# A change to a kernel

A Trainium2 kernel in raw Bass. Each change is traced through the code before it is run; then its result is given, and at the end why.

## The inputs

The reference program's inputs, by name, type and shape:

~~~text
x: float32 [12500, 64]
src: int32 [212500]
dst: int32 [212500]
edge_type_4: int32 [212500]
edge_weight: float32 [212500]
L0_gnn_W: float32 [4, 64, 64]
L0_gnn_b: float32 [4, 64]
L0_gnn_w_ih: float32 [192, 64]
L0_gnn_w_hh: float32 [192, 64]
L0_gnn_b_ih: float32 [192]
L0_gnn_b_hh: float32 [192]
L1_gnn_W1a: float32 [64, 128]
L1_gnn_b1a: float32 [128]
L1_gnn_W1b: float32 [128, 128]
L1_gnn_b1b: float32 [128]
L1_gnn_W2a: float32 [128, 128]
L1_gnn_b2a: float32 [128]
L1_gnn_W2b: float32 [128, 64]
L1_gnn_b2b: float32 [64]
L2_gnn_W: float32 [64, 64]
L2_gnn_b: float32 [64]
L2_gnn_gamma: float32 [64]
L2_gnn_beta: float32 [64]
L3_gnn_W_self: float32 [64, 64]
L3_gnn_b_self: float32 [64]
L3_gnn_W_neigh: float32 [64, 64]
L3_gnn_b_neigh: float32 [64]
~~~

## The kernel

This version passes the check below. Parts that the changes do not touch are left out, as marked.

~~~python
import concourse.bass as bass
from concourse import mybir
from contextlib import ExitStack
N = 12500
H = 64
E = 212500
K = 4
HID = 128
P = 128
NT = -(-N // P)
NP = NT * P
LAST = N - (NT - 1) * P
# ... lines 13 to 36 left out
G_TILES = 6
GROUPS = -(-NT // G_TILES)
SLOTS = 5
NS = 96
# ... lines 41 to 46 left out
WC = 18
# ... lines 48 to 52 left out
CHUNK = NS // G_TILES
PAIRS = CHUNK // 2
AHEAD_G = 8
GSTEPS = GROUPS * G_TILES
# ... lines 57 to 63 left out
P_GIN1, P_GIN2A, P_GIN2B, P_GCN, P_SAGE = 4, 5, 6, 7, 8
NPASS = 9
AGG = 256
EBATCH = ECOLS
KEY0 = 2 * NP
EXTRA = K * H + K
def build(nc, x, src, dst, edge_type, edge_weight, g_W, g_b, g_w_ih, g_w_hh, g_b_ih, g_b_hh,
# ... lines 71 to 75 left out
    ds = bass.ds
# ... lines 77 to 84 left out
    def sb(name, shape, dt):
        return top.enter_context(nc.sbuf_tensor(name, shape, dt))
# ... lines 87 to 89 left out
    hs = sb("hs", [P, NT, H], fp32)
    rows_now = sb("rows_now", [P, NT, 3 * H], bf16)
    WORK = 66048
    work = sb("work", [P, WORK // 4], fp32)
    class Carver:
        def __init__(self, base, size):
            self.views = {fp32: base, bf16: base.bitcast(bf16), i32: base.bitcast(i32), fp8: base.bitcast(fp8),
                          i16: base.bitcast(i16)}
            self.at, self.size = 0, size
        def take(self, n, dt):
            size = {bf16: 2, i16: 2, fp8: 1}.get(dt, 4)
            self.at = -(-self.at // 32) * 32
            a = self.at // size
            self.at += n * size
            assert self.at <= self.size, (self.at, self.size)
            return self.views[dt][:, a:a + n]
# ... lines 106 to 117 left out
    left_ws = [c.take(8 * LB, bf16).rearrange("p (a g) -> p a g", a=4) for _ in range(2)]
    lrec = [c.take(LB * 8, fp32).rearrange("p (g f) -> p g f", f=8) for _ in range(6)]
    squares = work[:, 0:NT * H]
    c = Carver(hs_flat, 4 * NT * H)
    doh_three = [c.take(3 * GB * P, bf16) for _ in range(2)]
    c = Carver(hs_flat, 4 * NT * H)
    src_l, dst_l, type_l = [c.take(ECOLS, i32) for _ in range(3)]
# ... lines 125 to 129 left out
    c = Carver(work[:, :], WORK)
    w_l, dst_f, key_f = [c.take(ECOLS, fp32) for _ in range(3)]
    below = key_f
    open_rows = c.take(ECOLS, fp32)
    lane_row, last_flags = c.take(P, fp32), c.take(NT + 1, fp32)
    QC = ECOLS // 4
    rec_stage = [c.take(QC * REC, fp32).rearrange("p (n f) -> p n f", f=REC) for _ in range(2)]
    c = Carver(rows_flat.bitcast(fp32), 6 * NT * H)
    zero_words = c.take(NSLOT * 8 // P // 8, fp32)
    pad_recs = c.take(WC * REC, fp32).rearrange("p (n f) -> p n f", f=REC)
    s_i, lo_i, dt_i, dl_i, sb_i = [c.take(QC, i32) for _ in range(5)]
    below96, cls_f, pos_a, pos_b, w_rest = [c.take(QC, fp32) for _ in range(5)]
    w_bf = [c.take(QC, bf16) for _ in range(2)]
    c = Carver(work[:, :], WORK)
    lo_all = c.take(G_TILES * TILE_SLOTS, bf16)
    oh_all = c.take(NS * P, fp8).rearrange("p (s q) -> p s q", q=P)
    oh_all_words = oh_all.rearrange("p s q -> p (s q)").bitcast(bf16)
    group_recs = c.take(G_TILES * GB * 8, fp32)
    group_lo = c.take(G_TILES * GB, bf16)
    win = [[c.take(WC * REC, fp32).rearrange("p (n f) -> p n f", f=REC) for _ in range(2)] for _ in range(2)]
    hot_b = c.take(WC * NCLS, bf16)
    before = c.take(NCLS, bf16), c.take(NCLS, bf16)
    key_i = c.take(4 * WC, i16).rearrange("p (t n o) -> p t n o", t=2, o=2)
    same = c.take(2 * WC * WC, bf16).rearrange("p (t n m) -> p t n m", t=2, m=WC)
    earlier = c.take(WC * WC, bf16).rearrange("p (o n m) -> p o n m", o=1, m=WC)
    here, key, rank, ahead, left, left_sum, pos, spare_pos = [
        c.take(2 * WC, fp32).rearrange("p (t n) -> p t n", t=2) for _ in range(8)]
    row_total = c.take(4, bf16)
    span_f = c.take(NT, fp32)[0:1, :]
    left_base = c.take(2, fp32)
    addr = [c.take(2 * WC, i32).rearrange("p (t n) -> p t n", t=2) for _ in range(2)]
    XC = 14
# ... lines 162 to 167 stand in the diff
    n_tmp = sb("n_tmp", [P, NT], fp32)
    tile_col = sb("tile_col", [P, 2], fp32)
    grid_col = sb("grid_col", [P, 2], fp32)
# ... lines 171 to 173 left out
    dl_all = sb("dl_all", [P, GROUPS * G_TILES, 2 * GB], bf16)
    lane_col = sb("lane_col", [P, 1], fp32)
    lane1_col = sb("lane1_col", [P, 1], fp32)
    bound_row = sb("bound_row", [P, NT + 1], fp32)
    bounds_col = sb("bounds_col", [P, 1], fp32)
# ... lines 179 to 189 stand in the diff
    row_i = sb("row_i", [P, 1], i32)
    start_f = sb("start_f", [P, 1], fp32)
    start_i = sb("start_i", [1, NT + 1], i32)
# ... lines 193 to 195 left out
    full_row = sb("full_row", [1, GROUPS * G_TILES], fp32)
    any_full = sb("any_full", [1, 1], i32)
    group_full = sb("group_full", [1, GROUPS], i32)
    full_lo = sb("full_lo", [1, NT], i32)
    full_hi = sb("full_hi", [1, NT], i32)
# ... lines 201 to 209 stand in the diff
    match_w = sb("match_w", [P, 4], fp32)
    edge_i = sb("edge_i", [P, 4], i32)
    edge_f = sb("edge_f", [P, 4], fp32)
# ... lines 213 to 243 left out
    row = sb("row", [P, HID], fp32)
    y = sb("y", [P, H], fp32)
    o = sb("o", [P, H], fp32)
# ... lines 247 to 253 stand in the diff
    rstd = sb("rstd", [P, 1], fp32)
    mean_all = sb("mean_all", [P, H], fp32)
    var_all = sb("var_all", [P, H], fp32)
    ln_sum = n_tmp
    ln_rstd = sb("ln_rstd", [P, NT], fp32)
    ps_agg = [top.enter_context(nc.psum_tensor(f"ps_agg{i}", [P, 1024], fp32)) for i in range(2)]
# ... lines 260 to 262 left out
    ps_mean = ps_agg[0][:, 512:512 + H]
# ... lines 264 to 318 left out
    rows_loaded = [sem(f"rows_loaded{i}") for i in range(7)]
# ... lines 320 to 329 left out
    tile_summed = sem("tile_summed")
# ... lines 331 to 345 left out
    stored = [sem(f"stored{i}") for i in range(3)]
# ... lines 347 to 391 left out
    SCATTERS = 2 * WC
    QTR = [slice(a * QC, (a + 1) * QC) for a in range(4)]
    CREDIT_T = 4
    STORE_KEPT = 16
    stores_of = {0: 1, 1: 1, 2: 1, 3: 1, P_GIN1: 2, P_GIN2B: 1, P_SAGE: 1}
    def lo_before(p):
        return NT * len([q for q in stores_of if q < p])
    def rows_before(p):
        return NT * len([q for q in (0, 1, 2, 3, P_GIN2B) if q < p])
    def stored_before(p, d3):
        return STORE_KEPT + sum(16 * n * len(range(d3, NT, 3)) for q, n in stores_of.items() if q < p)
    class At:
        def __init__(self, p, jj, i=0):
            self.p, self.jj, self.i = p, jj, i
            self.base = NT * p + jj
            self.gbase = GSTEPS * p + AHEAD_G + jj
        def d(self, more=0):
            return self.i * 6 + (self.jj + more)
        def tiles(self, more=0):
            return self.i * 6 + (self.base + more)
        def slot3(self, more=0):
            return (self.base + more) % 3
        def uses3(self, more=0):
            return self.i * 2 + (self.base + more) // 3
        def slot6(self, more=0):
            return (self.base + more) % 6
        def uses6(self, more=0):
            return self.i + (self.base + more) // 6
        def half(self, more=0):
            return (self.base + more) % 2
        def kept(self):
            return self.jj % 3
        def kept_uses(self):
# ... lines 425 to 430 stand in the diff
        def steps(self, more=0):
            return self.i * 6 + (self.n + more)
        def pairs(self, more=0):
            return self.i * (6 * PAIRS) + (self.n * PAIRS + more)
        def buf(self, more=0):
            return (self.n + more) % 3
        def uses(self, more=0):
            return self.i * 2 + (self.n + more) // 3
        def raw(self):
            return self.n % 2
        def raw_uses(self):
            return self.i * 3 + self.n // 2
        def chunk(self, more=0):
            return (self.n + more) % G_TILES
        def group(self, more=0):
            return self.i + (self.n + more) % GSTEPS // G_TILES
        def early(self):
            return isinstance(self.i, int) and self.n < 2
# ... lines 449 to 455 stand in the diff
        return NT if p > P_GIN1 else 0
    LOOPS = 15
    LONG = 5
    STRETCH = 6 * LONG
    def long_loop(engine, p, first, one):
        for jj in range(first, NT):
            one(At(p, jj))
    def by_six(engine, p, one, checks):
        checks(At(p, 1))
        for jj in range(1, 7):
            one(At(p, jj))
        with engine.Fori(1, LOOPS) as i:
            checks(At(p, 1, i))
# ... lines 469 to 479 stand in the diff
    def table_of(p):
        return table[p].ap()
    def rows_of(p):
        return table[p].ap().rearrange("(p s) f -> p s f", p=P)
    @block.sync
    def _(sp):
        def load_x():
            sp.dma_start(xs[:, 0:NT - 1, :], x[0:(NT - 1) * P, :].rearrange("(d p) f -> p d f", p=P)
                         ).then_inc(x_loaded, 16)
            sp.dma_start(xs[0:LAST, NT - 1, :], x[(NT - 1) * P:N, :]).then_inc(x_loaded, 16)
# ... lines 490 to 501 left out
        sp.dma_start(edge_recs.ap()[EPAD:EPAD + WIN, :].rearrange("(p n) f -> p n f", n=WC), pad_recs
# ... lines 503 to 513 left out
        def load_windows(q, par):
            for t in range(2):
                at = sp.value_load(start_i[0:1, ds(q * 2 + t, 1)], min_val=0, max_val=E)
                sp.dma_start(win[par][t], edge_recs.ap()[ds(at, WIN), :].rearrange("(p n) f -> p n f", n=WC)
                             ).then_inc(win_loaded[par], 16)
        def load_group(g):
            sp.wait_ge(lo_made, g)
            sp.sem_inc(sp_ran, 1)
            sp.dma_start(group_recs[0:ROWS, :].rearrange("p (j n) -> p j n", j=G_TILES),
                         slots.ap()[ds(g * (G_TILES * TILE_SLOTS), G_TILES * TILE_SLOTS), :]
                         .rearrange("(j p n) f -> p j (n f)", j=G_TILES, n=GB)).then_inc(recs_back, 16)
# ... lines 525 to 556 left out
        store_hot(GROUPS - 2)
        load_group(GROUPS - 1)
        spread_lo(GROUPS - 1)
        store_hot(GROUPS - 1)
        sp.wait_ge(src_hot_stored, 16 * GROUPS)
# ... lines 562 to 565 left out
        def load_oh(s):
            sp.dma_start(oh_words[s.buf()], src_onehots.ap()[ds(s.group() * P, P),
                                                             s.chunk() * CHUNK * P // 2:(s.chunk() + 1) * CHUNK * P // 2]
                         ).then_inc(oh_landed[s.buf()], 16)
        def load_weights(at, more):
            n = (at.jj + more) % 3
            sp.dma_start(grec[n][0:ROWS], slots.ap()[ds(at.d(more) * TILE_SLOTS, TILE_SLOTS), :]
                         .rearrange("(p n) f -> p n f", n=GB)).then_inc(grec_landed[n], 16)
        def load_recs(at, more):
            sp.dma_start(lrec[at.slot6(more)], slots.ap()[ds(at.d(more) * LEFT + POOL0, LEFT), :]
                         .rearrange("(p n) f -> p n f", n=LB)).then_inc(lrec_landed[at.slot6(more)], 16)
        def load_msgs(at, more):
            j, g = (at.jj + more) % G_TILES, at.i + (at.jj + more) // G_TILES
            if j == 0:
                for b in range(2):
                    sp.wait_ge(raw_written[b], at.i * 48 + (51 * at.p + 3 * ((at.jj + more) // G_TILES) + 3) * 16)
                    sp.sem_inc(sp_ran, 1)
            sp.dma_start(msgs[at.slot3(more)][0:ROWS].rearrange("p k b f -> p k (b f)"),
                         bounce.ap()[ds(g * ROWS + j * K * SLOTS, K * SLOTS), :]
                         .rearrange("(k u) (i f) -> (u i) k f", k=K, f=RUN)).then_inc(msgs_landed[at.slot3(more)], 16)
        def store_rows(at):
            p = at.p
            if p not in stores_of:
                return
            sp.wait_ge(lo_part_made, at.i * 6 + lo_before(p) + at.jj + 1)
            sp.sem_inc(sp_ran, 1)
            if p == P_SAGE:
                to = out[at.jj * P:N, :] if at.last() else out[ds(at.d() * P, P), :]
                sp.dma_start(to, out_rows[0:LAST if at.last() else P, at.kept(), :]).then_inc(stored[at.kept()], 16)
                return
# ... lines 596 to 601 stand in the diff
            known = isinstance(at.i, int)
            if at.p == P_SAGE and not (known and at.jj + 1 >= NT):
# ... lines 604 to 638 stand in the diff
                load_oh(Step(s.n + 2))
                if a == G_TILES:
                    load_msgs(at, 0)
            one_tile(At(p, 0))
# ... lines 643 to 650 stand in the diff
        for p in range(NPASS):
            one_pass(p)
        for x3 in range(3):
            sp.wait_ge(stored[x3], stored_before(NPASS, x3))
    @block.gpsimd
    def _(pool):
# ... lines 657 to 673 left out
        g.iota(lane_row, pattern=[[1, P]], base=0, **any_type)
        g.iota(bound_row[:, :], pattern=[[P, NT + 1]], base=0, **any_type)
        g.iota(lane_col[:, :], pattern=[[0, 1]], base=0, channel_multiplier=1, allow_small_or_imprecise_dtypes=True)
        g.iota(lane1_col[:, :], pattern=[[0, 1]], base=1, channel_multiplier=1, allow_small_or_imprecise_dtypes=True)
        g.iota(bounds_col[:, :], pattern=[[0, 1]], base=0, channel_multiplier=P, allow_small_or_imprecise_dtypes=True)
        for a in range(2):
            g.iota(dump_at[a][:, :, :], pattern=[[WC * P, 2], [P, WC]], base=DUMP + a * 2 * WC * P, channel_multiplier=1,
# ... lines 681 to 689 left out
        g.memset(mean_f[:, :], 1.0 / N)
# ... lines 691 to 717 left out
        def one_tile(at):
            pool.wait_ge(lrec_landed[at.slot6()], at.uses6(6) * 16)
            pool.sem_inc(pool_ran, 1)
            pool.wait_ge(tile_summed, at.tiles(CREDIT_T - 2))
# ... lines 722 to 731 left out
        for p in range(NPASS):
            if p == P_SAGE:
                rest_of = squares.rearrange("p (d f) -> p d f", f=H)
                pool.wait_ge(bn_scale, 1)
                for a in range(NCH):
                    hc = hs[:, a * CH:(a + 1) * CH, :]
                    g.tensor_tensor(hc, hc, bn_gamma[:, :].rearrange("p (o f) -> p o f", o=1)
                                    .to_broadcast([P, CH, H]), ALU.mult).then_inc(ch_scaled, 1)
# ... lines 740 to 752 left out
            else:
                for x3 in range(3):
                    pool.wait_ge(stored[x3], stored_before(p, x3))
# ... lines 756 to 759 left out
    def _(pe):
        mm, turn = nc.tensor.matmul, nc.tensor.transpose
# ... lines 762 to 769 left out
        mm(ps_pair[1][0:NT + 1, 0:1], last_flags, ones_f[:, 0:1], start=True, stop=True).then_inc(row_counted, 1)
# ... lines 771 to 789 left out
        mm(ps_pair[0][0:K, 0:3 * H], bias_k[:, :], ihT[:, :], start=True, stop=True).then_inc(products_made, 1)
        pe.wait_ge(products_copied, 1)
        pe.wait_ge(edges_kept, 3)
        def rank_pair(q):
# ... lines 794 to 800 left out
            mm(ps_gate[:, 2:6], ones_b[:, :], row_total, start=True, stop=True).then_inc(base_summed, 1)
# ... lines 802 to 806 left out
        def general_sums(at):
# ... lines 808 to 817 left out
            with pe.If(0 < full):
                pe.wait_ge(pair_copied, step_of(at).pairs() if has_step(at) else GSTEPS * PAIRS * (p + 1))
                pe.sem_inc(pe_ran, 1)
                with pe.Fori(0, tiles_in_group(at)) as j:
                    lo = pe.value_load(full_lo[0:1, ds(g * G_TILES + j, 1)], min_val=0, max_val=EBATCH)
                    hi = pe.value_load(full_hi[0:1, ds(g * G_TILES + j, 1)], min_val=0, max_val=EBATCH)
                    with pe.If(lo < hi):
                        clear(True)
                        with pe.Fori(lo, hi):
                            pe.reg_add(answers, answers, 1)
                            pe.wait_ge(general_dve, answers)
                            mm(ps_pair[1][:, 0:P], spread, eye_bf[:, :], start=True, stop=True).then_inc(general_pe, 1)
# ... lines 830 to 851 left out
        def pair(s, m):
            bank = ps_pair[m % 2]
            if m == 0:
                pe.wait_ge(oh_landed[s.buf()], s.uses(3) * 16)
                pe.sem_inc(pe_ran, 1)
            if not (s.early() and s.n == 0 and m < 2):
                pe.wait_ge(pair_copied, s.pairs(m - 1))
                pe.sem_inc(pe_ran, 1)
            for a in range(2):
                last = mm(bank[:, a * 3 * H:(a + 1) * 3 * H], oh[s.buf()][:, 2 * m + a, :],
                          rows_now[:, s.chunk() * CHUNK + 2 * m + a, :], start=a == 0, stop=a == 1)
            last.then_inc(pair_summed, 1)
# ... lines 864 to 881 left out
        def left_over_batch(at, b):
# ... lines 883 to 903 left out
            if end:
                last.then_inc(tile_summed, 1)
        def turn_sums(at):
            p = at.p
            pe.wait_ge(sum_taken, at.tiles(1))
            if p in (P_GIN1, P_GIN2B):
                before = NT * (0 if p == P_GIN1 else 1) + at.jj
                if not (isinstance(at.i, int) and before == 0):
# ... lines 912 to 916 left out
            elif p == P_GIN2A:
                return
            elif p == P_GIN2B:
                turn(ps_turn[:, 0:P], state[at.half()][:, :], eye[:, :])
                last = turn(ps_turn[:, P:2 * P], agg_sb[:, 0:P], eye[:, :])
            elif p == P_SAGE:
# ... lines 923 to 927 left out
        def first_product(at):
# ... lines 929 to 932 left out
            if p < P_GIN1:
                mm(ps_gate[:, 0:4 * H], turned[0:H + 1 + K, 2 * P:3 * P], state_w[:, :], start=True, stop=False)
                mm(ps_gate[:, 0:3 * H], turned[:, 0:P], typed_v[0][:, :], start=False, stop=False)
                last = mm(ps_gate[:, 0:3 * H], turned[:, P:2 * P], typed_v[1][:, :], start=False, stop=True)
            elif p == P_GIN1:
                last = mm(ps_gate[:, 0:P], g1a[:, :], turned[0:H, 0:P], start=True, stop=True)
            elif p == P_GIN2B:
                mm(ps_gate[:, 0:P], g2a[0][:, :], turned[0:H, 0:P], start=True, stop=False)
                last = mm(ps_gate[:, 0:P], g2a[1][:, :], turned[0:H, P:2 * P], start=False, stop=True)
            elif p == P_GCN:
                last = mm(ps_gate[:, 0:H], turned[0:H, 0:P], conv_w[:, :], start=True, stop=True)
            else:
                mm(ps_gate[:, 0:H], turned[0:H, 0:P], selfT[:, :], start=True, stop=False)
                mm(ps_gate[:, 0:H], ones_f[0:1, :], sage_row, start=False, stop=False)
                last = mm(ps_gate[:, 0:H], turned[0:H, P:2 * P], neighT[:, :], start=False, stop=True)
            last.then_inc(gate_summed, 1)
        def second_product(at):
# ... lines 950 to 957 stand in the diff
            if p not in (P_GIN1, P_GIN2B):
                return
            n, w, bias = (HID, g1b, g1b_row) if p == P_GIN1 else (H, g2b, g2b_row)
            pe.wait_ge(hid_copied, at.i * 6 + mlps(p) + at.jj + 1)
            mm(ps_turn[:, 2 * P:2 * P + n], hidT[:, :], w[:, :], start=True, stop=False)
            mm(ps_turn[:, 2 * P:2 * P + n], ones_f[0:1, :], bias, start=False, stop=True).then_inc(mlp_summed, 1)
        def one_tile(at):
# ... lines 965 to 970 stand in the diff
            sum_pair(0)
            grid(at, 0, 4)
            sum_pair(1)
            grid(at, 4, 8)
            if prev is not None:
# ... lines 976 to 980 left out
            if prev is not None:
# ... lines 982 to 990 left out
            if prev is not None:
                second_product(prev)
            left_over_batch(at, 4)
        pe.sem_inc(tile_summed, CREDIT_T)
        for p in range(NPASS):
            if p == P_SAGE:
                cols, part = CH * H, CH * H // 2
                for a in range(NCH):
                    pe.wait_ge(bn_squared, a + 1)
                    for k in range(2):
                        last = mm(ps_gate[:, 0:part], mean_f[:, :],
                                  squares[:, a * cols + k * part:a * cols + (k + 1) * part],
# ... lines 1003 to 1009 stand in the diff
                    pair(Step(GSTEPS * p + a), m)
            if p == P_GCN:
                mm(ps_mean, zeros_b[:, :], rows_now[:, 0, 0:H], start=True, stop=False)
            one_tile(At(p, 0))
            full = pe.value_load(any_full[0:1, 0:1], min_val=0, max_val=1)
            with pe.If(full < 1):
                long_loop(pe, p, 1, one_tile)
# ... lines 1017 to 1024 stand in the diff
        a_ = nc.scalar.activation
        act.wait_ge(pads_set, 2)
# ... lines 1027 to 1034 left out
        for n in range(NT // XC):
            at = slice(n * XC, (n + 1) * XC)
            a_(rows_now[:, at, 0:H], xs[:, at, :], ACT.Copy).then_inc(x_high, 1)
        def x_middle(n):
            at = slice(n * XC, (n + 1) * XC)
            act.wait_ge(x_rest, n + 1)
            a_(rows_now[:, at, H:2 * H], x_left[n % 2], ACT.Copy).then_inc(x_mid, 1)
# ... lines 1042 to 1050 left out
        act.dma_start(rows_of(0), rows_now[:, :, :]).then_inc(first_stored, 16)
# ... lines 1052 to 1054 left out
        def copy_pair(s, m):
            if m == 0 and not s.early():
                act.wait_ge(raw_written[s.raw()], s.raw_uses() * 16)
            act.wait_ge(pair_summed, s.pairs(m + 1))
            a_(raw[s.raw()][0:ROWS, m // 2, 2 * (m % 2):2 * (m % 2) + 2, 0:3 * H],
               ps_pair[m % 2][0:ROWS, 0:6 * H].rearrange("p (b f) -> p b f", b=2), ACT.Copy).then_inc(pair_copied, 1)
        def move_out(s):
            act.wait_ge(pair_copied, s.pairs(PAIRS))
            act.sem_inc(act_ran, 1)
            act.dma_start(bounce.ap()[ds(s.group() * ROWS, ROWS), s.chunk() * SB * RUN:(s.chunk() + 1) * SB * RUN],
                          raw[s.raw()][0:ROWS].rearrange("p i b f -> p (i b f)")).then_inc(raw_written[s.raw()], 16)
# ... lines 1066 to 1077 left out
        def after_first(at):
# ... lines 1079 to 1086 left out
            elif p == P_GCN:
                act.wait_ge(o_biased, at.d(1))
                a_(hs[:, ds(at.d(), 1), :].rearrange("p o f -> p (o f)"), o[:, :], ACT.Relu).then_inc(relu_made, 1)
# ... lines 1090 to 1109 left out
        def high(at):
# ... lines 1111 to 1113 left out
            to, frm, _ = parts(at)
# ... lines 1115 to 1118 left out
            act.wait_ge(stored[at.kept()], at.i * (32 * stores_of[p]) + stored_before(p, at.kept())
                        + 16 * stores_of[p] * (at.jj // 3))
            a_(to[:, :, 0:H], frm, ACT.Copy).then_inc(hi_made, 1)
        def middle(at):
# ... lines 1123 to 1125 left out
            to, _, frm = parts(at)
            act.wait_ge(rest_made, at.i * 6 + lo_before(p) + at.jj + 1)
            a_(to[:, :, H:2 * H], frm, ACT.Copy).then_inc(mid_made, 1)
        def one_tile(at):
# ... lines 1130 to 1145 left out
            if prev is not None:
# ... lines 1147 to 1149 left out
            if older is not None and normed:
                middle(older)
            if prev is not None:
# ... lines 1153 to 1155 left out
            if s is not None:
                move_out(s)
            if prev is not None:
                (root if normed else high)(prev)
        act.wait_ge(ones_set, 1)
        for p in range(NPASS):
# ... lines 1162 to 1164 left out
            if p == P_SAGE:
                sq_of = squares.rearrange("p (d f) -> p d f", f=H)
                for n in range(NCH):
                    at = slice(n * CH, (n + 1) * CH)
                    act.wait_ge(bn_centred, n + 1)
                    a_(sq_of[:, at, :], hs[:, at, :], ACT.Square).then_inc(bn_squared, 1)
                act.wait_ge(bn_var_copied, 1)
                a_(var_all[:, :], var_all[:, :], ACT.Sqrt, bias=epsilon[:, :]).then_inc(bn_std, 1)
                for n in range(NCH + 2):
                    if n < NCH:
                        at = slice(n * CH, (n + 1) * CH)
                        act.wait_ge(ch_centred, n + 1)
                        a_(sq_of[:, at, :], hs[:, at, :], ACT.Square).then_inc(ch_squared, 1)
                    if 1 <= n <= NCH:
# ... lines 1179 to 1182 left out
                        act.wait_ge(ch_done, n)
                        a_(rows_now[:, at, 0:H], xs[:, at, :], ACT.Copy).then_inc(ch_hi, 1)
                    if n >= 2:
# ... lines 1186 to 1201 stand in the diff
            if normed:
                root(end)
            high(end)
            middle(end)
    @block.vector
    def _(dve):
        v = nc.vector
        dve.wait_ge(pool_consts, 1)
# ... lines 1210 to 1219 stand in the diff
        v.tensor_scalar(last_flags, bound_row[:, :], dst_f[:, ECOLS - 1:ECOLS], None, ALU.is_gt
                        ).then_inc(flags_made, 1)
        def record_part(n):
# ... lines 1223 to 1234 left out
            v.scalar_tensor_tensor(out=word(IDX).bitcast(i32), in0=lo_i, scalar=float(NT), in1=s_i, op0=ALU.mult,
# ... lines 1236 to 1241 left out
            v.scalar_tensor_tensor(out=cls_f, in0=type_l[:, at], scalar=float(NS), in1=s_i, op0=ALU.mult, op1=ALU.add)
            v.tensor_scalar(word(PEN), s_i, float(NS), 1000.0, ALU.is_ge, ALU.mult)
            v.tensor_copy(word(DT), dt_i)
            dve.drain()
            v.scalar_tensor_tensor(out=word(2), in0=type_l[:, at], scalar=float(P), in1=word(DL), op0=ALU.mult,
                                   op1=ALU.add)
            v.tensor_tensor(w_rest, w_l[:, at], word(W0), ALU.subtract)
            v.scalar_tensor_tensor(out=pos_a, in0=sb_i, scalar=-0.75, in1=s_i, op0=ALU.mult, op1=ALU.add)
            v.scalar_tensor_tensor(out=word(CLS), in0=cls_f, scalar=1.0, in1=below96, op0=ALU.add, op1=ALU.mult)
# ... lines 1251 to 1255 left out
            v.tensor_scalar(word(GPOS), pos_b, float(SB), None, ALU.mult)
# ... lines 1257 to 1281 left out
        v.scalar_tensor_tensor(out=start_f[0:NT + 1, :], in0=row_f[0:NT + 1, :], scalar=float(ECOLS),
                               in1=start_f[0:NT + 1, :], op0=ALU.mult, op1=ALU.add).then_inc(start_made, 1)
# ... lines 1284 to 1304 left out
        def x_rest_of(n):
# ... lines 1306 to 1308 left out
            v.tensor_tensor(x_left[n % 2], xs[:, at, :], rows_now[:, at, 0:H], ALU.subtract).then_inc(x_rest, 1)
# ... lines 1310 to 1314 left out
        def rank_pair(q, uses, par):
# ... lines 1316 to 1326 left out
            for t in range(2):
                v.tensor_tensor(hot[t].rearrange("p n (h o) -> p n h o", o=2),
# ... lines 1329 to 1331 left out
                                .to_broadcast([P, WC, NCLS // 2, 2]), ALU.is_equal).then_inc(hot_made[t], 1)
# ... lines 1333 to 1400 left out
            v.tensor_tensor(addr[par], pos, dump_at[par][:, :, :], ALU.add).then_inc(addr_made, 1)
            dve.drain()
        def lo_of(g):
            dve.wait_ge(recs_back, g * 16 + 16)
            v.tensor_copy(group_lo[0:ROWS, :], group_recs[0:ROWS, :].rearrange("p (n f) -> p n f", f=8)[:, :, LO])
            v.tensor_copy(dl_all[0:ROWS, ds(g * G_TILES, G_TILES), :].rearrange("p j (n o) -> p (j n) o", o=2),
                          group_recs[0:ROWS, :].rearrange("p (n f) -> p n f", f=8)[:, :, DL:DL + 1]
                          .to_broadcast([ROWS, G_TILES * GB, 2])).then_inc(lo_made, 1)
        def src_hot(g, first):
# ... lines 1410 to 1413 left out
            lo_tiles = lo_all.rearrange("p (j u i n) -> p j u i n", j=G_TILES, u=SLOTS, i=NI)
            oh_tiles = oh_all[:, :, 0:ROWS].rearrange("p (i b) (j n u) -> p i b j n u", b=SB, j=G_TILES, n=K)
            for j in range(G_TILES):
# ... lines 1417 to 1421 left out
        def windows(i, u, known):
            rank_pair(i * 6 + u, i * 3 + (u // 2 + 1), u % 2)
            if u % 3 == 1 and not (known and 6 * i + u < 4):
                lo_of(i * 2 + (u // 3 - 1))
            if u % 3 == 2 and not (known and 6 * i + u < 5):
                src_hot(i * 2 + (u // 3 - 1), known and 6 * i + u == 5)
# ... lines 1428 to 1430 left out
        columns = iota512[:, 0:WC]
        v.tensor_tensor(earlier[:, 0, :, :], columns.rearrange("p (n o) -> p n o", o=1).to_broadcast([P, WC, WC]),
                        columns.rearrange("p (o n) -> p o n", o=1).to_broadcast([P, WC, WC]), ALU.is_gt)
# ... lines 1434 to 1444 left out
        for g in (GROUPS - 2, GROUPS - 1):
            lo_of(g)
            src_hot(g, False)
        dve.drain()
        v.tensor_tensor(span_f, full_hi[:, :], full_lo[:, :], ALU.subtract)
# ... lines 1450 to 1455 stand in the diff
        v.tensor_reduce(out=any_full[:, :], in_=full_row[:, :], axis=AX.X, op=ALU.max).then_inc(full_known, 1)
        dve.wait_ge(setup_done, 1)
        questions = dve.alloc_register("questions")
        dve.reg_mov(questions, 0)
        def tile(t, at):
            return t[:, ds(at.d(), 1), :].rearrange("p o f -> p (o f)")
# ... lines 1462 to 1469 left out
        def make_grid(at, more):
            to = halves(doh_one[at.half(more)][0:ROWS], GB)
            last = v.tensor_tensor(to, numbers(ROWS, GB),
                                   spread(dl_all[0:ROWS, ds(at.d(more), 1), :].rearrange("p o n -> p (o n)"), ROWS, GB),
                                   ALU.is_equal)
            if at.p == P_SAGE:
# ... lines 1476 to 1480 left out
                for a in range(3):
                    last = v.tensor_tensor(halves(doh_three[at.half(more)][0:ROWS, a * GB * P:(a + 1) * GB * P], GB), to,
                                           spread(ws[:, a, :], ROWS, GB), ALU.mult)
            last.then_inc(doh_made, 1)
        def make_left(at, more):
# ... lines 1486 to 1493 left out
            weights = range(3) if at.p == P_SAGE else ()
# ... lines 1495 to 1497 left out
            plain = 3 if at.p == P_SAGE else 0
            to = [halves(hots[:, a * LB * P:(a + 1) * LB * P], LB) for a in range(4)]
            last = v.tensor_tensor(to[plain], numbers(P, LB), spread(ws[:, 3, :], P, LB), ALU.is_equal)
            if at.p == P_SAGE:
                dve.drain()
                for a in weights:
                    last = v.tensor_tensor(to[a], to[3], spread(ws[:, a, :], P, LB), ALU.mult)
            last.then_inc(loh_made, 1)
        def take_state(at):
            if at.p < P_GIN1:
                v.tensor_reduce(out=state[at.half()][:, 0:H],
                                in_=tile(rows_now, at).rearrange("p (a f) -> p f a", a=3), axis=AX.X, op=ALU.add)
            elif at.p in (P_GIN2B, P_SAGE):
# ... lines 1511 to 1517 stand in the diff
                if p == 0:
                    v.tensor_copy(counts[:, ds(at.d(), 1), 1:K + 1].rearrange("p o k -> p (o k)"), typed[:, :, 3 * H])
                v.tensor_reduce(out=agg_sb[:, :].rearrange("p (k f) -> p k f", k=K),
# ... lines 1521 to 1523 left out
                if careful:
                    v.tensor_tensor(agg_sb[:, :], agg_sb[:, :], more[:, 0:K * H], ALU.add)
                    if p == 0:
                        n = tile(counts, at)[:, 1:K + 1]
                        v.tensor_tensor(n, n, more[:, K * H:EXTRA], ALU.add)
                    dve.drain()
                last = v.tensor_copy(state[at.half()][:, H:H + K + 1], tile(counts, at))
            else:
                to = tile(hs, at) if p == P_GIN2A else agg_sb[:, 0:H]
# ... lines 1533 to 1537 left out
                if p == P_SAGE:
                    dve.drain()
                    last = v.tensor_scalar(to, to, inv_n[:, ds(at.d(), 1)], None, ALU.mult)
# ... lines 1541 to 1546 left out
        def normalize(at):
            p, order = at.p, {3: 0, P_GIN2B: 1, P_SAGE: 2}
            to = {3: row[:, 0:H], P_GIN2B: o[:, :], P_SAGE: out_rows[:, at.kept(), :]}[p]
            if p == P_SAGE:
                dve.wait_ge(stored[at.kept()], at.i * 32 + stored_before(p, at.kept()) + 16 * (at.jj // 3))
# ... lines 1552 to 1554 left out
            last = v.tensor_scalar(to, y[:, :], moments[:, 0:1], rstd[:, :], ALU.subtract, ALU.mult)
            if p == P_SAGE:
# ... lines 1557 to 1562 left out
            if p == P_GIN2B:
                v.tensor_scalar(row[:, 0:H], to, rsqrt_n[:, ds(at.d(), 1)], None, ALU.mult).then_inc(row_made, 1)
# ... lines 1565 to 1583 left out
        def candidate(at):
            if at.p < P_GIN1:
# ... lines 1586 to 1589 left out
                v.scalar_tensor_tensor(out=cand[:, :], in0=cand[:, :], scalar=0.5, in1=ps_gate[:, 2 * H:3 * H],
                                       op0=ALU.mult, op1=ALU.add).then_inc(cand_made, 1)
            elif at.p == P_GCN:
                dve.wait_ge(gate_summed, turns(at))
                v.scalar_tensor_tensor(out=o[:, :], in0=ps_gate[:, 0:H], scalar=rsqrt_n[:, ds(at.d(), 1)],
                                       in1=conv_b[:, :], op0=ALU.mult, op1=ALU.add).then_inc(o_biased, 1)
# ... lines 1596 to 1622 left out
        def general_sums(at):
# ... lines 1624 to 1627 left out
            dve.wait_ge(tile_summed, at.tiles(CREDIT_T))
# ... lines 1629 to 1631 left out
            with dve.Fori(0, tiles_in_group(at)) as j:
                d = g * G_TILES + j
                lo = dve.value_load(full_lo[0:1, ds(d, 1)], min_val=0, max_val=EBATCH)
                hi = dve.value_load(full_hi[0:1, ds(d, 1)], min_val=0, max_val=EBATCH)
# ... lines 1636 to 1707 left out
        def one_tile(at, careful=False):
            p, known = at.p, isinstance(at.i, int)
# ... lines 1710 to 1736 left out
        def bn_and_norm():
# ... lines 1738 to 1758 left out
            v.tensor_tensor(bn_gamma[:, :], bn_gamma[:, :], var_all[:, :], ALU.mult).then_inc(bn_scale, 1)
# ... lines 1760 to 1771 left out
            def scale(n):
# ... lines 1773 to 1778 left out
                v.tensor_tensor(xs[:, at, :], hs[:, at, :], per_node(ln_rstd, at), ALU.mult).then_inc(ch_done, 1)
# ... lines 1780 to 1786 left out
        for p in range(NPASS):
# ... lines 1788 to 1802 left out
            if p in range(1, P_SAGE):
                for a in range(7):
                    dve.wait_ge(rows_loaded[a], 16 * p)
# ... lines 1806 to 1841 left out
~~~

## The check

Each version is built for the chip and then run in the instruction-level simulator with its race detector on. The run must end, and the outputs must be finite and agree with the reference within bounds. A version can fail by a data race, a semaphore race, a deadlock, NaN or inf, wrong values, a read of memory that it has not written, or a refusal by the build. The simulator fills memory that was never written with NaN and refuses most reads of bytes that still belong to an earlier tile.

## Change 1, to the kernel above

~~~diff
--- before.py
+++ after.py
@@ -162,6 +162,9 @@
     c = Carver(hs_flat, 4 * NT * H)
     hot = [t.rearrange("p (n c) -> p n c", c=NCLS) for t in (c.take(WC * NCLS, bf16), hot_b)]
     x_left = [c.take(XC * H, fp32).rearrange("p (d f) -> p d f", f=H) for _ in range(2)]
+    c = Carver(work[:, :], WORK)
+    c.at = 64512
+    dump_at = [c.take(2 * WC, fp32).rearrange("p (t n) -> p t n", t=2) for _ in range(2)]
     counts = sb("counts", [P, NT, K + 1], fp32)
     inv_n = sb("inv_n", [P, NT], fp32)
     rsqrt_n = sb("rsqrt_n", [P, NT], fp32)
@@ -179,11 +182,9 @@
     eye = sb("eye", [P, P], fp32)
     eye_bf = sb("eye_bf", [P, P], bf16)
     above = sb("above", [P, P], bf16)
-    not_above = sb("not_above", [P, P], bf16)
     ones_b = sb("ones_b", [P, P], bf16)
     ones_f = sb("ones_f", [P, P], fp32)
     mean_f = sb("mean_f", [P, P], fp32)
-    mean_tail = sb("mean_tail", [P, P], fp32)
     tail_col = sb("tail_col", [P, 1], fp32)
     epsilon = sb("epsilon", [P, 1], fp32)
     row_f = sb("row_f", [P, 1], fp32)
@@ -201,9 +202,8 @@
     over_col = sb("over_col", [P, 2], fp32)
     wide_col = sb("wide_col", [P, 2], fp32)
     room_col = sb("room_col", [P, 2], fp32)
-    extra = sb("extra", [P, G_TILES, EXTRA], fp32)
+    extra = sb("extra", [P, G_TILES + 2, EXTRA], fp32)
     zeros_b = sb("zeros_b", [P, P], bf16)
-    dump_at = [sb(f"dump_at{i}", [P, 2, WC], fp32) for i in range(2)]
     quad = sb("quad", [P, K], fp32)
     quad_now = sb("quad_now", [P, K], fp32)
     match = sb("match", [P, K], fp32)
@@ -247,7 +247,7 @@
     mlp = sb("mlp", [P, H], fp32)
     left_over = sb("left_over", [P, HID], fp32)
     stage = sb("stage", [P, 3, 2, 3 * H], bf16)
-    out_rows = sb("out_rows", [P, 3, H], fp32)
+    out_rows = stage[:, :, 0, 0:2 * H].bitcast(fp32)
     stats = sb("stats", [P, nc.vector.BN_STATS_DIM], fp32)
     moments = sb("moments", [P, 2], fp32)
     std = sb("std", [P, NT], fp32)
@@ -425,6 +425,8 @@
             return self.i * 2 + self.jj // 3
         def last(self):
             return isinstance(self.i, int) and self.jj == NT - 1
+        def place(self):
+            return self.jj % 6 + (6 if isinstance(self.i, int) and self.jj >= 6 * (GROUPS - 1) else 0)
     class Step:
         def __init__(self, n, i=0):
             self.n, self.i = n, i
@@ -449,7 +451,13 @@
     def step_of(at):
         return Step(at.gbase, at.i)
     def has_step(at):
-        return not (isinstance(at.i, int) and at.jj + AHEAD_G >= GSTEPS)
+        return at.p < P_GCN or not (isinstance(at.i, int) and at.jj + AHEAD_G >= GSTEPS)
+    EARLY = NT + AHEAD_G - GSTEPS
+    def done_early(p):
+        return EARLY + 1 if 0 < p < P_SAGE else 0
+    def next_chunk(at):
+        ahead = at.jj + AHEAD_G - GSTEPS
+        return ahead if isinstance(at.i, int) and 0 <= ahead and at.p < P_GCN else None
     def turns(at):
         return at.i * 6 + NT * len([q for q in range(at.p) if q != P_GIN2A]) + at.jj + 1
     def mlps(p):
@@ -469,11 +477,11 @@
             for jj in range(1, 7):
                 one(At(p, jj, i))
         for jj in range(6 * LOOPS + 1, NT):
-            if jj % G_TILES == 1:
+            if jj == 6 * LOOPS + 1:
                 checks(At(p, jj))
             one(At(p, jj))
     def tiles_in_group(at):
-        return NT - at.jj + 1 if at.jj == NT - 1 else G_TILES
+        return G_TILES + 2 if isinstance(at.i, int) and at.jj > 6 * (GROUPS - 2) else G_TILES
     def general_views(at):
         t = loh_at[at.half(1)]
         return t[:, 0:P], t[:, P:2 * P], t[:, 2 * P:2 * P + CW], t[:, 4 * P:8 * P]
@@ -596,6 +604,11 @@
             for h in range(stores_of[p]):
                 sp.dma_start(rows_of(p + 1 + h)[:, ds(at.d(), 1), :], stage[:, at.kept(), h:h + 1, :]
                              ).then_inc(stored[at.kept()], 16)
+        def reload(p, a):
+            lo, hi = a * CHUNK, min((a + 1) * CHUNK, NT)
+            for x3 in range(3):
+                sp.wait_ge(stored[x3], stored_before(p, x3) + 16 * stores_of.get(p, 0) * len(range(x3, hi, 3)))
+            sp.dma_start(rows_now[:, lo:hi, :], rows_of(p + 1)[:, lo:hi, :]).then_inc(rows_loaded[a], 16)
         def one_tile(at):
             sp.wait_ge(tile_summed, at.tiles(CREDIT_T - 1))
             sp.sem_inc(sp_ran, 1)
@@ -604,35 +617,35 @@
                 load_weights(at, 1)
             if not (known and at.jj + 4 >= NT):
                 load_recs(at, 4)
+            elif at.p < P_SAGE:
+                load_recs(At(at.p + 1, at.jj + 4 - NT), 0)
             if not (known and at.jj + 1 >= NT):
                 load_msgs(at, 1)
             if has_step(at):
                 s = step_of(at)
                 sp.wait_ge(pair_summed, s.pairs())
                 sp.sem_inc(sp_ran, 1)
-                if not (known and at.jj + AHEAD_G + 2 >= GSTEPS):
+                if at.p < P_GCN or not (known and at.jj + AHEAD_G + 2 >= GSTEPS):
                     load_oh(Step(s.n + 2, s.i))
+                if known and at.p < P_GCN and NT <= at.jj + 6 <= NT + 4:
+                    reload(at.p, at.jj + 6 - NT)
             if not (known and at.jj <= 2):
                 store_rows(At(at.p, at.jj - 3, at.i))
         def one_pass(p):
-            for x3 in range(3):
-                sp.wait_ge(stored[x3], stored_before(p, x3))
             sp.wait_ge(tile_summed, NT * p + CREDIT_T)
-            if 0 < p < P_SAGE:
-                for a in range(7):
-                    sp.dma_start(rows_now[:, a * CHUNK:min((a + 1) * CHUNK, NT), :],
-                                 rows_of(p)[:, a * CHUNK:min((a + 1) * CHUNK, NT), :]).then_inc(rows_loaded[a], 16)
             if p == P_SAGE:
                 sp.wait_ge(ch_lo, NCH)
                 sp.dma_start(rows_of(p), rows_now[:, :, :]).then_inc(sage_written, 16)
             at = At(p, 0)
-            for a in range(4):
-                load_recs(at, a)
+            if p == 0:
+                for a in range(4):
+                    load_recs(at, a)
             if p == P_SAGE:
                 load_weights(at, 0)
-            for a in range(2):
-                load_oh(Step(GSTEPS * p + a))
-            for a in range(AHEAD_G):
+            if done_early(p) == 0:
+                for a in range(2):
+                    load_oh(Step(GSTEPS * p + a))
+            for a in range(max(done_early(p) - 1, 0), AHEAD_G):
                 s = Step(GSTEPS * p + a)
                 if s.n > 0:
                     sp.wait_ge(pair_summed, s.pairs())
@@ -643,8 +656,15 @@
             one_tile(At(p, 1))
             one_tile(At(p, 2))
             long_loop(sp, p, 3, one_tile)
-            for jj in range(NT - 3, NT):
-                store_rows(At(p, jj))
+            store_rows(At(p, NT - 3))
+            store_rows(At(p, NT - 2))
+            if p < P_GCN:
+                reload(p, 5)
+            store_rows(At(p, NT - 1))
+            if p < P_GCN:
+                reload(p, 6)
+            for x3 in range(3):
+                sp.wait_ge(stored[x3], stored_before(p + 1, x3))
         for x3 in range(3):
             sp.sem_inc(stored[x3], STORE_KEPT)
         sp.wait_ge(ones_set, 1)
@@ -950,8 +970,8 @@
             p = at.p
             if p == P_GCN:
                 pe.wait_ge(relu_made, at.d(1))
-                last = mm(ps_mean, (mean_tail if at.last() else mean_f)[:, :],
-                          hs[:, ds(at.d(), 1), :].rearrange("p o f -> p (o f)"),
+                n = LAST if at.last() else P
+                last = mm(ps_mean, mean_f[0:n, :], hs[0:n, ds(at.d(), 1), :].rearrange("p o f -> p (o f)"),
                           start=False, stop=at.last())
                 if at.last():
                     last.then_inc(bn_mean, 1)
@@ -965,6 +985,8 @@
             first = isinstance(at.i, int) and at.jj == 0
             prev = None if first else At(at.p, at.jj - 1, at.i)
             s = step_of(at) if has_step(at) else None
+            if next_chunk(at) is not None:
+                pe.wait_ge(rows_loaded[next_chunk(at)], 16 * (at.p + 1))
             def sum_pair(m):
                 if s is not None:
                     pair(s, m)
@@ -1003,7 +1025,7 @@
                                   start=a + k == 0, stop=a == NCH - 1 and k == 1)
                 last.then_inc(bn_var, 1)
                 pe.wait_ge(ch_lo, NCH)
-            for a in range(AHEAD_G):
+            for a in range(done_early(p), AHEAD_G):
                 if a < 7 and p in range(1, P_SAGE):
                     pe.wait_ge(rows_loaded[a], 16 * p)
                 for m in range(PAIRS):
@@ -1017,8 +1039,19 @@
             with pe.If(0 < full):
                 by_six(pe, p, one_tile, general_sums)
             end = At(p, NT - 1)
+            more = Step(GSTEPS * (p + 1) + EARLY)
+            if p < P_GCN:
+                pe.wait_ge(rows_loaded[EARLY], 16 * (p + 1))
+                for m in range(4):
+                    pair(more, m)
             turn_sums(end)
+            if p < P_GCN:
+                pair(more, 4)
+                pair(more, 5)
             first_product(end)
+            if p < P_GCN:
+                pair(more, 6)
+                pair(more, 7)
             second_product(end)
     @block.scalar
     def _(act):
@@ -1186,16 +1219,27 @@
                         at = slice((n - 2) * CH, (n - 1) * CH)
                         act.wait_ge(ch_rest, n - 1)
                         a_(rows_now[:, at, H:2 * H], sq_of[:, at, :], ACT.Copy).then_inc(ch_mid, 1)
-            for a in range(AHEAD_G):
+            for a in range(done_early(p), AHEAD_G):
                 for m in range(PAIRS):
                     copy_pair(Step(GSTEPS * p + a), m)
                 move_out(Step(GSTEPS * p + a))
             one_tile(At(p, 0))
             long_loop(act, p, 1, one_tile)
             end, normed = At(p, NT - 1), p in (3, P_GIN2B, P_SAGE)
+            more = Step(GSTEPS * (p + 1) + EARLY)
+            if p < P_GCN:
+                for m in range(4):
+                    copy_pair(more, m)
             (high if normed else middle)(At(p, NT - 2))
             copy_turned(end)
+            if p < P_GCN:
+                copy_pair(more, 4)
+                copy_pair(more, 5)
             after_first(end)
+            if p < P_GCN:
+                copy_pair(more, 6)
+                copy_pair(more, 7)
+                move_out(more)
             if normed:
                 middle(At(p, NT - 2))
             after_second(end)
@@ -1210,10 +1254,8 @@
         v.tensor_scalar(eye[:, :], lane_row, lane_col[:, :], None, ALU.is_equal)
         v.tensor_scalar(eye_bf[:, :], lane_row, lane_col[:, :], None, ALU.is_equal)
         v.tensor_scalar(above[:, :], lane_row, lane_col[:, :], None, ALU.is_gt)
-        v.tensor_scalar(not_above[:, :], lane_row, lane_col[:, :], None, ALU.is_le)
         v.tensor_scalar(tail_col[:, :], lane_col[:, :], float(LAST), None, ALU.is_lt)
         dve.drain().then_inc(dve_consts, 1)
-        v.tensor_scalar(mean_tail[:, :], mean_f[:, :], tail_col[:, :], None, ALU.mult)
         dve.wait_ge(edges_loaded, 16 * 12)
         v.tensor_copy(dst_f, dst_l).then_inc(dst_made, 1)
         dve.drain()
@@ -1450,6 +1492,9 @@
         v.tensor_reduce(out=group_full[:, :], in_=full_row[:, :].rearrange("o (g j) -> o g j", j=G_TILES), axis=AX.X,
                         op=ALU.max)
         dve.drain()
+        v.tensor_tensor(group_full[:, GROUPS - 2:GROUPS - 1], group_full[:, GROUPS - 2:GROUPS - 1],
+                        group_full[:, GROUPS - 1:GROUPS], ALU.max)
+        dve.drain()
         v.tensor_tensor(span_f, span_f, full_row[:, 0:NT], ALU.mult)
         dve.drain()
         v.tensor_tensor(full_hi[:, :], span_f, full_lo[:, :], ALU.add)
@@ -1511,7 +1556,7 @@
                 v.tensor_copy(state[at.half()][:, 0:H], tile(hs if at.p == P_GIN2B else xs, at))
         def take_sums(at, careful=False):
             p, acc = at.p, ps_agg[at.half()]
-            more = extra[:, at.jj % G_TILES, :]
+            more = extra[:, at.place(), :]
             dve.wait_ge(tile_summed, at.tiles(CREDIT_T + 1))
             if p < P_GIN1:
                 typed = acc[:, :].rearrange("p (k w) -> p k w", k=K)
~~~

### Trace

1. Hunks in order.
- `dump_at` moves from own tensors to `work` at byte 64512.
- `not_above` and `mean_tail` go. `extra` gets `G_TILES + 2` slots. `out_rows` becomes a fp32 view of `stage`.
- `At.place()` indexes `extra`. `has_step` is always true for p < 7. `EARLY`, `done_early`, `next_chunk` are new.
- `by_six` checks once in its last loop, at jj = 91. `tiles_in_group` gives 8 there.
- SP: `reload` fills `rows_now` chunks during the previous pass. `load_recs` and `load_oh` cross the pass border. The `stored` waits move to the pass end.
- PE: the mean matmul uses 84 rows for the last tile. There is a wait on `rows_loaded[next_chunk]`, and a step `more` is interleaved at the end.
- ACT: matching copies and `move_out(more)`.
- DVE: two constants go, `group_full` is merged, `extra` is indexed by `place()`.

2. Constants: NT = 98, LAST = 84, GROUPS = 17, GSTEPS = 102, CHUNK = 16, PAIRS = 8, AHEAD_G = 8, EARLY = 98+8-102 = 4. Tile jj of pass p runs step 102p+8+jj. Tiles 94 to 97 run steps 0 to 3 of pass p+1, `more` is step 4, and `range(done_early(p), AHEAD_G)` gives 5, 6, 7. Each step occurs once. Pass 7 stops at jj = 93, and pass 8 has `done_early` 0, so it runs 0 to 7 itself.

3. One-hot loads. In pass p < 7 tile jj loads step jj+10, up to 107, which is step 5 of the next pass. The prologue from a = 4 loads 6, 7, 8, 9. Pass 0 loads 0, 1, then 2 to 9. Pass 7 stops at jj = 91 with step 101. Every step is loaded once. Step 107 goes into buffer 107 % 3 = 104 % 3, and SP has waited for `s.pairs()` with s.n = 105, so step 104 is summed. The a = 4 load (step 6) waits for steps up to 3, its buffer's last user. `group()` takes n modulo 102, so the address is group 0. This closes.

4. Can `reload` overwrite a chunk that PE still reads? `NT <= at.jj + 6 <= NT + 4` gives jj = 92..96, chunks 0..4. Chunk a is last read by step 96+a. At jj = 92+a SP has waited for all steps below 100+a. Chunk 5 follows the jj = 97 wait (steps through 104), and its last old reader is step 101. No PE read remains.

5. DVE also reads `rows_now`, through `take_state` for p < 4. Chunk 4 covers tiles 64..79; before jj = 96 SP has passed `store_rows` of tile 92, whose wait on `lo_part_made` follows that state. Chunk 5 (80..95) comes after `store_rows(At(p, NT - 2))`, chunk 6 (96, 97) after `store_rows(At(p, NT - 1))`. In pass 5 `store_rows` returns before its wait, but `take_state` reads `rows_now` only for p < P_GIN1, and PE is covered by step 4. This closes too.

6. Is the table row in DRAM landed before `reload` reads it? The wait is `stored_before(p, x3) + 16 * stores_of * len(range(x3, hi, 3))`. For chunk 5, hi = 96: slots 0, 1 and 2 each need 32 tiles. The store of tile 96 (slot 0) is already issued; could its increments meet the wait in place of tile 93's? The Trainium skill's DMA page warns about exactly two DMAs in flight on one semaphore. Here `high` for tile 96 waits `stored[at.kept()]` for `at.jj // 3` = 32 earlier tiles before it rewrites `stage`, so tile 93 has landed before tile 96's store is issued. For pass 4, both halves of a tile count and the wait is for 32 per tile. Pass 5 reads `rows_of(6)`, written in pass 4 as h = 1. Sound.

7. Deadlock at the border. PE at jj = 94 waits `rows_loaded[0]`, issued by SP at jj = 92, which needs tiles through 90 summed and steps through 99; PE has done both by jj = 93. `more` needs `rows_loaded[4]`, issued at SP jj = 96, which needs tile 94 summed and steps through 103 (jj = 95). The stores SP passes before that are of tile 92 and earlier. `load_msgs` for group 16 needs steps through 101, moved out at jj = 93. There is no cycle.

8. Interleaving of `more`. `pair(m)` waits for `s.pairs(m - 1)` copies. PE does 0..3, `turn_sums`, 4, 5, `first_product`, 6, 7. ACT does copies 0..3, `copy_turned`, 4, 5, `after_first`, 6, 7. `pair` 5 needs 4 copies, made before `copy_turned`. `pair` 6 needs copy 4, which follows `copy_turned`, fed by `turn_sums`. `first_product` precedes pairs 6 and 7 on PE, and `after_first` precedes their copies on ACT. The orders agree. The step's `rows_loaded[5]` in the next prologue comes from SP after tile 96's low part, which needs nothing behind that wait; `rows_loaded[6]` needs tile 97's, whose PE work is already issued.

9. `bounce` group 0 is rewritten from jj = 94. Its readers are `load_msgs` for tiles 0..5 of the same pass, landed and summed long before. `raw` reuse follows `raw_uses() = n // 2` over a global n, and `(51 * at.p + 3 * g + 3)` still counts the same steps.

10. Left-over records. At jj = 94..97 the load is for tile jj-94 of pass p+1, with base 98p+jj+4, the same slot as `slot6(4)`; that slot's user, tile jj-2, is summed (`tiles(CREDIT_T - 1)`). Pass 0 alone preloads its four. For pass 8 the four slots now live through the batch norm, which writes `squares = work[:, 0:NT * H]`, 25088 bytes. Does `lrec` lie there? `lrec` is the last take of its carver, but the carver's earlier takes are left out. `raw` (two of 16 x 194 bf16, 12416 bytes) and three one-hot buffers (6144) plus `msgs` would put it beyond 25088 if they precede it; the printed lines do not settle this.

11. General path. jj = 91 checks tiles 90..97, eight of them, indices up to 97 in `full_lo`. `place()` gives 0..5 for 90..95 and 6, 7 for 96, 97, inside `G_TILES + 2`. Inside `Fori`, tiles jj-1 = 0..5 give places 0..5. `group_full[15]` takes the maximum with `group_full[16]`, after one drain and before another, so group 16 alone still triggers the check. The fill of `extra` is left out.

12. `dump_at`: 64512+144 = 64656, aligned to 64672, +144 = 64816, below 66048. Pool writes it by `iota` in the preamble and DVE reads it in `rank_pair`; afterwards it is dead. The setup carvers must end below 64512; REC, NCLS and TILE_SLOTS are left out, so the sums cannot be formed.

13. `out_rows`: 128 bf16 at a row start make 64 fp32, with stride 384 bf16 = 192 fp32, word aligned. `normalize` in pass 8 waits `stored_before(p, kept)` before writing, so old stores from `stage` have landed. The mean matmul uses partitions 0..83 of both operands, contraction 84, output 128 partitions, and the padding rows drop out as `mean_tail` made them do. Per partition, space changes by +2080-256-512-288-768 = +256 bytes.

14. Weighing. No printed line yields a cycle, a wrong count or an unordered access. The riskiest new access is `reload` of chunk 5 and 6, closed by `lo_part_made` in `store_rows` and the `stored` slot wait in `high`. What remains open are two placements: `lrec` against `squares`, and `dump_at` against the setup carvers. The counts across the border match everywhere, so the forecast is that the version passes, with overlap in `work` as the remaining risk.

Verdict before the run: it passes the check (chance of passing: 75 in 100).

### Result

The version failed with a data race.

~~~text
RaceCondition: Single-core race (core 0)
WRITE(rows_now) without proper synchronization with prior op READ(rows_now) which is PE instruction #32898, but this WRITE is only synchronized with PE instructions through #32895. The current op is SDMA packets on HWDGE queue of SP (qSPDynamicHW) engines 0,1,2,3,4,5,6,7,8,9,10,11,12,13,14,15 (#2621 on engine 0).
Prior Instruction I-83134 :  PE Matmult out=[dt.float32@ps_agg0_set:[[1024, 128], [1, 192]]] in=[dt.bfloat16@rows_now_set+18432:[[18816, 128], [1, 192]], dt.bfloat16@eye_bf_set:[[128, 128], [1, 128]]] start_tensor_calc=False stop_tensor_calc=True tile_size=(128, 128) tile_position=(0, 0)  update:S[tile_summed]++1
Current Instruction I-7246 :  SP DMACopy wait:S[stored2]>=3088 out=[dt.bfloat16@rows_now_set+18432:[[18816, 128], [1, 384]]] in=[dt.bfloat16@node_rows6_set+18432:[[18816, 128], [1, 384]]] queue=qSPDynamicHW mode=Copy oob_is_err=True cce_op=AluOpType.bypass single_packet=False ant_dge_precooked=True  update:S[rows_loaded6]+=16
~~~

## Trying a fix

The DMA into `rows_now_set+18432` (tile 96, as 96 x 192 = 18432; 384 elements are tiles 96 and 97) reads `node_rows6`, so it is `reload(5, 6)`. The unfinished reader is the `eye_bf` matmul on tile 96's own row, which increments `tile_summed`. Step 4 of the trace counts only one-hot step readers. At jj = 97 SP has waited for `tiles(CREDIT_T - 1)`, with four credits only tile 95. In storing passes `lo_part_made` covers the rest; in pass 5 `store_rows` returns first, and `stored2` 3088 = 16 + 2048 + 1024 counts only earlier passes. The added `reload(p, 6)` thus precedes the wait in `one_pass`. A repair must order chunk 6 after tile 97; waiting there keeps the other chunks early. Chunks 0 to 5 end at tile 95 and are covered.

~~~diff
--- before.py
+++ after.py
@@ -663,4 +663,5 @@
             store_rows(At(p, NT - 1))
             if p < P_GCN:
+                sp.wait_ge(tile_summed, NT * (p + 1) + CREDIT_T)
                 reload(p, 6)
             for x3 in range(3):
~~~

The wait counts tile 97 of the pass, hence also the reported read of tile 96. It is the value that `one_pass` awaits next, so no new count arises. Tile 97 needs chunk 3 at most, and `more` chunk 4, both already issued; no cycle follows. It uses no memory. The left-out placements of `lrec` against `squares` matter only in pass 8, which the first run may not have reached, and remain the main risk. Chance of passing: 80 in 100.

The patched version passed the check.

The run bears out that `reload(p, 6)` lacked an order after PE's last sums, of which the message names tile 96's; the patched version was not run on a chip. It cures the fault. It only moves the load of chunk 6 in pass 5 behind tile 97's sum; chunks 0 to 5 are still loaded as early as the change wanted. That `lo_part_made` covers chunk 6 in storing passes rests on left-out lines. The run reported no clash in `work`; no run tested that placement alone.

## Why change 1 failed

The rule comes from the Trainium skill's overview: engines run independently, and unsynchronised access to one memory is a real hazard. Before the change `sp.wait_ge(tile_summed, NT * p + CREDIT_T)` stood ahead of all seven loads, so every tile of the previous pass was summed, whether or not that pass stored rows. On a chip (not run) tile 96 or 97 could take pass 6's rows.

The trace in hindsight. Step 4 fails. "No PE read remains" counted only `pair`, and step 5 leaned on it for pass 5: "PE is covered by step 4".

`s.chunk()` is at most 5, so `pair` never reads chunk 6. Yet PE's prologue waits on `rows_loaded[a]` for `a < 7`, which points to another PE reader of tiles 96 and 97. Setting that beside the early return in pass 5 would have pointed to the missing order, although the matmul itself stands in left-out lines.

Step 8 is also false for pass 5: it says `rows_loaded[5]` and `rows_loaded[6]` come after low parts, but pass 5 makes SP wait for none. Step 14 closed the chunk 6 reload with `lo_part_made` and `stored`, neither of which binds in pass 5. The overlaps left open in steps 10 and 12 were not reported when the patched version ran.

To carry over. When a reload moves ahead of a pass-end wait, list every instruction that reads each chunk, on every engine, and evaluate the remaining waits in every pass; in a pass that stores nothing, store-based waits reduce to values already met.
